# A change to a kernel

A Trainium2 kernel in raw Bass. Each change is traced through the code before it is run; then its result is given, and at the end why.

## The inputs

From the reference program:

~~~python
kernel_name = 'mk_adj_resnorm_d4_adj_r2_c8d3b8'
~~~

The reference program's inputs, by name, type and shape:

~~~text
x: float32 [8192, 64]
adj: float32 [8192, 8192]
L0_gnn_W: float32 [64, 64]
L1_gnn_t: float32 [1]
L2_gnn_W_weight: float32 [64, 64]
L2_gnn_W_bias: float32 [64]
L3_gnn_W_gat: float32 [64, 64]
L3_gnn_a_gat: float32 [128, 1]
L3_gnn_w_ih_e: float32 [192, 128]
L3_gnn_w_hh_e: float32 [192, 64]
L3_gnn_b_ih_e: float32 [192]
L3_gnn_b_hh_e: float32 [192]
L3_gnn_w_ih_n: float32 [192, 64]
L3_gnn_w_hh_n: float32 [192, 64]
L3_gnn_b_ih_n: float32 [192]
L3_gnn_b_hh_n: float32 [192]
~~~

## The kernel

This version passes the check below. Parts that the changes do not touch are left out, as marked.

~~~python
from collections import namedtuple
from contextlib import ExitStack
import concourse.bass as bass
from concourse import mybir
F32 = mybir.dt.float32
BF16 = mybir.dt.bfloat16
F16 = mybir.dt.float16
F8 = mybir.dt.float8e4
I32 = mybir.dt.int32
ALU = mybir.AluOpType
ACT = mybir.ActivationFunctionType
AX = mybir.AxisListType
P = 128
N = 8192
D = 64
ROWS = 8
SB = N // ROWS
Q = 4
KK = SB // P // Q
G = SB // P
TILES = N // P
HALF = 512
H_SCALE = 4096.0
L_SCALE = 2048.0
CQ = 32
# ... lines 26 to 28 left out
SLOPE = 0.2
SLOTS = 19
ACC_SLOT = 13
LATE_SLOT = 14
PT_SLOT = 16
SIGN_SLOTS = 4
LEFT_BANKS = 4
KEPT_FROM = 4
Visit = namedtuple("Visit", "n sweep row col kind layer half")
LAST_ROWS = [(3, (2, 1, 3, 0), None), (0, (0,), None), (2, (2, 1, 0), None), (1, (1, 0), None),
             (4, (0, 1, 2, 3, 4), None), (5, (0, 1, 2, 3, 4, 5), None), (6, (0, 1, 2, 3, 4, 5, 6), None),
             (7, (0, 6, 2, 4), 0), (7, (6, 0, 2, 4), 1)]
CELLS = [(p, (half or 0) * (G // 2), G if half != 0 else G // 2) for p, (_, _, half) in enumerate(LAST_ROWS)]
# ... lines 42 to 47 stand in the diff
    def visit(sweep, row, col, kind, layer=None, half=None):
        out.append(Visit(len(out), sweep, row, col, kind, layer, half))
    for r in range(ROWS):
        late = 1 if r >= ROWS - 2 else max(r - 1, 0)
# ... lines 52 to 90 left out
    for r, cols, half in LAST_ROWS:
# ... lines 92 to 94 left out
VISITS = order_of_visits()
FIRST_OF = {s: min(v.n for v in VISITS if v.sweep == s) for s in range(1, 6)}
IN_SWEEP = {s: [v for v in VISITS if v.sweep == s] for s in range(1, 6)}
# ... lines 98 to 187 left out
    mine = [t for t in SLOT if t < FIRST_OF[2] * Q and SLOT[t] in slots]
# ... lines 189 to 194 left out
SIGN_ROWS = [(4, r) for r in range(6, -1, -1)] + [(5, p) for p in range(len(LAST_ROWS))]
EXTRA_AFTER = FIRST_OF[5] + len(LAST_ROWS[0][1]) + len(LAST_ROWS[1][1]) - 1
def build(nc, adj, x_in, diag_in, w0, w2t, b2, wg, wgt, a_gat, wihe, whhe, bihe, bhhe, wihn, whhn, bihn, bhhn, out):
    ctx = ExitStack()
    with ctx:
        def sb(name, shape, dt=F32):
            return ctx.enter_context(nc.sbuf_tensor(name, shape, dt))
        def pb(name, shape):
            return ctx.enter_context(nc.psum_tensor(name, shape, F32))
        def sem(name):
            return ctx.enter_context(nc.semaphore(name))
        X = sb("X", [P, TILES, 2 * D])
        ring = sb("ring", [P, SLOTS, KK, SB])
        signs = sb("signs", [P, SIGN_SLOTS, KK, SB], F8)
        scanned = signs[:, :, :, :].rearrange("p s k i -> p (s k i)").bitcast(F16).rearrange("p (s k i) -> p s k i", s=2, k=KK)
        PT = ring[:, PT_SLOT:PT_SLOT + 2, :, :].rearrange("p s k i -> p (s k i)").rearrange("p (r i) -> p r i", r=ROWS)
        acc = ring[:, ACC_SLOT, :, :]
        EH = ring[:, 5, 0, :].rearrange("p (g c) -> p g c", g=G)
        ET = ring[:, 5, 1, :].rearrange("p (g c) -> p g c", g=G)
        gates = ring[:, 6:8, :, :].rearrange("p s k i -> p (s k i)").rearrange("p (g n c) -> p g n c", g=G, n=2)
        H = ring[:, 8:10, :, :].rearrange("p s k i -> p (s k i)").bitcast(F16).rearrange("p (t c) -> p t c", t=TILES)
        ST = ring[:, 10:14, :, :].rearrange("p s k i -> p (s k) i")
        late = ring[:, LATE_SLOT, :, :].rearrange("p k i -> p (k i)")
        v, w, z = [late[:, n * HALF:n * HALF + HALF].rearrange("p (g c) -> p g c", g=G) for n in range(3)]
        U = late[:, 3 * HALF:4 * HALF]
        later = ring[:, LATE_SLOT + 1, :, :].rearrange("p k i -> p (k i)")
        shifted = later[:, 0:HALF]
# ... lines 222 to 232 stand in the diff
        root_out = sb("root_out", [P, G])
        dinv = sb("dinv", [P, TILES])
        diag = sb("diag", [P, TILES])
        sign_count = sb("sign_count", [P, TILES])
        neg_count = sb("neg_count", [P, TILES])
        neg_sum = sb("neg_sum", [P, 1])
        any_neg = sb("any_neg", [1, 1], I32)
        ident = sb("ident", [P, P])
        off_diag = sb("off_diag", [P, P])
        ones = sb("ones", [P, 1])
        ones_8 = sb("ones_8", [P, CQ], F8)
        fold_count = sb("fold_count", [P, 2])
        both0 = sb("both0", [P, P])
        both2 = sb("both2", [P, P])
        both_g = sb("both_g", [P, P])
        stack_g = sb("stack_g", [P, D])
        turn_by = {2: both0[:, :], 3: ident[:, :], 4: both2[:, :], 5: both_g[:, :]}
        wgt_sb = sb("wgt_sb", [D, D])
        a_sb = sb("a_sb", [D, 2])
        score_w = sb("score_w", [P, 2])
        cnt = sb("cnt", [P, 3, TILES])
        some = sb("some", [P, 2, TILES])
        none = sb("none", [P, 2, TILES])
        ee = sb("ee", [P, 4, G])
        ex = sb("ex", [P, 3, G])
        fs = sb("fs", [P, 3, G])
# ... lines 259 to 263 left out
        mid = pb("mid", [P, SB])
# ... lines 265 to 283 left out
        def gate_bank(u, g):
            if u < LAST_CELL:
                return mid[:, g % 2 * HALF:g % 2 * HALF + HALF]
            return (tail[:, 0:HALF], tail[:, HALF:SB], even[:, HALF:SB], odd[:, HALF:SB])[g - CELLS[u][1]]
# ... lines 288 to 296 left out
        late_loaded = sem("late_loaded")
# ... lines 298 to 326 left out
        sp_made = sem("sp_made")
# ... lines 328 to 333 left out
        e_made = sem("e_made")
        sums_turned = sem("sums_turned")
        e_shifted = sem("e_shifted")
        exp_made = sem("exp_made")
        eh_built = sem("eh_built")
        et_made = sem("et_made")
# ... lines 340 to 345 stand in the diff
        edge_rz_made = sem("edge_rz_made")
        edge_cand_ready = sem("edge_cand_ready")
        edge_cand_made = sem("edge_cand_made")
# ... lines 349 to 369 left out
            return (hi, lo) if sweep == 3 else (lo, hi)
        def halves(sweep):
            lo, hi = slice(0, HALF), slice(HALF, SB)
# ... lines 373 to 378 stand in the diff
        @block.sync
        def _(sp):
            waited = {}
            def wait(semaphore, name, n):
                if n > waited.get(name, 0):
                    sp.wait_ge(semaphore, n)
                    waited[name] = n
            held = {}
            def load(vis):
                for q in range(Q):
# ... lines 389 to 398 left out
                    elif s == ACC_SLOT:
# ... lines 400 to 405 left out
                    else:
                        at = (vis.row * ROWS + vis.col) * Q + q * KK
                        for j in range(KK):
                            sp.dma_start(tile_view(ring[:, s, :, :], vis)[:, j * KK:j * KK + KK, :],
                                         adj[at + j].rearrange("p (k i) -> p k i", k=KK)
                                         [:, :, vis.half * HALF:vis.half * HALF + HALF]).then_inc(loaded[s], 16)
            for vis in VISITS[:EXTRA_AFTER + 1]:
                load(vis)
                if vis.sweep == 1 and vis.n % ROWS == 1:
# ... lines 415 to 417 left out
                    sp.dma_start(x_stage[:, :], x_in[:, r * HALF:r * HALF + HALF]).then_inc(x_loaded[r], 16)
# ... lines 419 to 433 left out
            def store(u):
                p, g0, g1 = CELLS[u]
                at = slice(LAST_ROWS[p][0] * G + g0, LAST_ROWS[p][0] * G + g1)
                sp.wait_ge(y_ready, u + 1)
                sp.dma_start(out.rearrange("p (t c) -> p t c", t=TILES)[:, at, :], X[:, at, 0:D]).then_inc(stored, 16)
# ... lines 439 to 446 left out
            sp.wait_ge(stored, 16 * len(CELLS))
        @block.gpsimd
        def _(pool):
# ... lines 450 to 489 left out
            nc.gpsimd.memset(x_stage[:, :], 0.0).then_inc(late_zeroed, 1)
            pool.wait_ge(late_zeroed, 1)
            def put_late(dst, src):
                pool.dma_start(dst, src).then_inc(late_loaded, 16)
            put_late(b2_sb, b2.partition_broadcast(P))
            for n, (bih, bhh) in enumerate(((bihe, bhhe), (bihn, bhhn))):
                at = n * 4 * D
# ... lines 497 to 505 left out
            def fix(vis):
                for q in range(Q):
# ... lines 508 to 511 left out
                    for kk, at in diagonal_blocks(vis, q):
                        sub = tile_view(ring[:, SLOT[t], :, :], vis)[:, kk, at:at + P]
                        if vis.layer == 2:
                            last = nc.gpsimd.tensor_tensor(sub, sub, ident[:, :], ALU.add)
                        else:
                            last = nc.gpsimd.tensor_tensor(sub, sub, off_diag[:, :], ALU.mult)
                    last.then_inc(fixed, 1)
            for vis in IN_SWEEP[4]:
                if vis.kind == "alone":
                    fix(vis)
                if vis.n == visit_at(4, 2, 2):
                    pool.wait_ge(pe_used, PE_NO[END3])
                    pool.wait_ge(act_seen, ACT_END3)
                    nc.gpsimd.memset(ST[:, :, :], 0.0).then_inc(st_zeroed, 1)
# ... lines 526 to 533 left out
        def _(pe):
# ... lines 535 to 540 left out
            def product_alone(src, layer, k_tile, into, first):
                c = layer % 2 * D
                for kk in range(KK):
                    for h in range(2):
                        last = nc.tensor.matmul(into[h * D:h * D + D, :], X[:, k_tile + kk, c:c + D],
# ... lines 546 to 548 left out
            def product_half(src, k_tile, into, first):
                for kk in range(Q):
                    h = kk % 2
                    last = nc.tensor.matmul(into[h * D:h * D + D, :], X[:, k_tile + kk, D:2 * D], src[:, kk, :],
                                            start=first and kk < 2, stop=False, skip_group_check=True)
                return last
            def product_half_signs(src, k_tile, into, first):
                for kk in range(Q):
                    last = nc.tensor.matmul(into[:, 0:HALF], H[:, k_tile + kk, :], src[:, kk, :],
                                            start=first and kk == 0, stop=False, skip_group_check=True)
                return last
            def product_pair(src, k_tile, into, first):
                for h in range(2):
                    for kk in range(KK):
                        last = nc.tensor.matmul(into[:, h * HALF:h * HALF + HALF], X[:, k_tile + kk, :],
# ... lines 564 to 566 left out
            def add_own(row, into):
                for h in range(2):
                    for g in range(G // 2):
                        last = nc.tensor.matmul(into[h * D:h * D + D, g * P:g * P + P],
# ... lines 571 to 573 left out
            def counts(into, src, first):
                for half in range(2):
                    for kk in range(KK):
                        c = (2 * half + kk) * CQ
                        last = nc.tensor.matmul(into[c:c + CQ, :], ones_8[:, :], src[:, kk, half * HALF:half * HALF + HALF],
                                                start=first, stop=False, skip_group_check=True, tile_position=(0, c))
                return last
            def turn_counts(into):
                for t in range(G // 2):
                    last = nc.tensor.matmul(into[:, 2 * t:2 * t + 2], cnt_sb[:, t * P:t * P + P], fold_count[:, :],
                                            start=True, stop=True)
                return last
            def turn_sums(src, by):
                for t in range(G // 2):
                    last = nc.tensor.matmul(turned_halves[:, :, t, :], src[:, t * P:t * P + P], by, start=True, stop=True)
                return last
            def product_signs(src, k_tile, into, first):
                for kk in range(KK):
                    for h in range(2):
                        cols = slice(h * HALF, h * HALF + HALF)
                        last = nc.tensor.matmul(into[:, cols], H[:, k_tile + kk, :], src[:, kk, cols],
# ... lines 595 to 598 left out
            def kept_product(t, r, col):
                into = left_sums[r % LEFT_BANKS]
# ... lines 601 to 610 left out
            for r in range(ROWS):
# ... lines 612 to 634 left out
                if r == 0:
                    pe.wait_ge(weights_loaded, 16 * WEIGHT_LOADS)
                    for half in range(2):
                        for c in range(2):
                            last = nc.tensor.matmul(score_ps[half * D:half * D + D, c:c + 1], wgt_sb[:, :],
                                                    a_sb[:, (half + c) % 2:(half + c) % 2 + 1], start=True, stop=True)
                    last.then_inc(score_made, 1)
# ... lines 642 to 644 left out
                for g in range(G):
                    last = nc.tensor.matmul(turned_deg[:, g:g + 1], wide_tmp[:, g * P:g * P + P], ones[:, :],
                                            start=True, stop=True)
                last.then_inc(deg_turned, 1)
# ... lines 649 to 653 left out
            def turn_if_due(n, q):
# ... lines 655 to 659 left out
                if (sweep, row) in PAIR_ROWS:
                    pe.wait_ge(u_made, PAIR_ROWS.index((sweep, row)) + 1)
# ... lines 662 to 671 left out
            def alone(vis):
                a = ALONE_NO[vis.n]
                bank = ALONE_BANK[vis.n]
                into = alone_sums[bank]
# ... lines 676 to 682 left out
                for q in range(Q):
                    t = vis.n * Q + q
                    arrived(t)
                    product_alone(ring[:, SLOT[t], :, :], vis.layer, vis.col * G + q * KK, into, q == 0).then_inc(pe_used, 1)
                    turn_if_due(vis.n, q)
            def pair(vis):
# ... lines 689 to 691 left out
                into = pair_bank(*key)
# ... lines 693 to 700 left out
                for q in range(Q):
                    t = vis.n * Q + q
                    arrived(t)
                    product_pair(ring[:, SLOT[t], :, :], vis.col * G + q * KK, into, first and q == 0).then_inc(pe_used, 1)
                    turn_if_due(vis.n, q)
                if vis.sweep == 4:
                    rows_before = pr - PAIR_ROWS.index((4, 6))
                    if first and rows_before:
                        pe.wait_ge(lo_copied, rows_before)
                        pe.wait_ge(sp_made, rows_before)
# ... lines 711 to 730 left out
            def extra():
                pe.wait_ge(x_made[3], ROWS)
                pe.wait_ge(left_read, 1)
                pe.wait_ge(lo_copied, SIGN_ROWS.index((5, 0)) + 1)
                pe.wait_ge(sp_made, SIGN_ROWS.index((5, 0)) + 1)
# ... lines 736 to 738 left out
                for m in range(ROWS):
# ... lines 740 to 742 left out
                    for j in range(ROWS):
                        n = m * ROWS + j
                        k_tile = (m + j) % ROWS * G
                        for q in range(Q):
                            pe.wait_ge(neg_masked, n * Q + q + 1)
                            product_alone(ring[:, q, :, :], 3, k_tile + q * KK, neg_sums, j == 0 and q == 0)\
# ... lines 749 to 757 left out
            def cell_scores(u):
                p, g0, g1 = CELLS[u]
                r = LAST_ROWS[p][0]
                pe.wait_ge(sp_made, SIGN_ROWS.index((5, p)) + 1)
                if u:
                    pe.wait_ge(gates_read, gates_before(u))
                else:
                    pe.wait_ge(t_read, len(CHAINS))
                    pe.wait_ge(stack_made, 1)
                for g in range(g0, g1):
# ... lines 768 to 775 stand in the diff
                    pe.wait_ge(last_left_kept, 1)
                for t in range(G // 2):
                    mine = sums_home(p)[:, t * P:t * P + P]
                    if g1 - g0 == G:
                        last = nc.tensor.matmul(turned_halves[:, :, t, :], mine, both_g[:, :], start=True, stop=True)
                    else:
                        last = nc.tensor.matmul(turned[:, g0 + t, :], mine, stack_g[:, :], start=True, stop=True)
                last.then_inc(sums_turned, 1)
            def edge_gates(u, g, into):
# ... lines 785 to 793 stand in the diff
                for g in range(g0, G if u == LAST_BUT_ONE else g1):
                    last = nc.tensor.transpose(mid[:, g * P:g * P + P], EH[:, g, :], ident[:, :])
                last.then_inc(et_made, 1)
            def state_gates(g, into):
                nc.tensor.matmul(into[:, D:4 * D], ET[:, g, :], w_rest[:, 0:3 * D],
                                 start=False, stop=True, skip_group_check=True).then_inc(edges_made, 1)
            def node_gates(g, into):
                nc.tensor.matmul(into[:, 0:4 * D], EL[:, g - CELLS[LAST_CELL][1], :], w_rest[:, 3 * D:7 * D],
                                 start=True, stop=True, skip_group_check=True).then_inc(gates_made, 1)
            def cell_gates(u):
                p, g0, g1 = CELLS[u]
                pe.wait_ge(et_copied, u + 1)
                pe.wait_ge(late_loaded, 16 * LATE_LOADS)
# ... lines 807 to 814 stand in the diff
                src = tile_view(ring[:, SLOT[t], :, :], vis)
                if vis.half is None:
                    product_alone(src, 3, vis.col * G + q * KK, left_sums[p % 2], first and q == 0).then_inc(pe_used, 1)
# ... lines 818 to 835 left out
            def sign_sums_may_begin(p, first):
# ... lines 837 to 839 left out
                if first and p >= 1:
                    pe.wait_ge(lo_copied, SIGN_ROWS.index((5, p)) - 1)
                    pe.wait_ge(sp_made, SIGN_ROWS.index((5, p)) - 1)
            done = 0
            for p, (r, cols, half) in enumerate(LAST_ROWS):
                for c in cols:
                    vis = IN_SWEEP[5][done]
                    if done >= len(IN_SWEEP[5]) - 3:
                        break
                    first = c == cols[0]
# ... lines 850 to 860 left out
                    else:
                        for q in range(Q):
                            last_product(vis, p, q, first)
# ... lines 864 to 875 stand in the diff
                        with pe.If(flag > 0):
                            extra()
                        pe.nop()
                    for u, at in enumerate(CELL_AT):
# ... lines 880 to 886 stand in the diff
            mine = range(CELLS[LAST_CELL][1], G)
            for q in range(Q):
                last_sign_product(before, LAST_CELL, q, False)
                last_product(before, LAST_CELL, q, False)
                if q == 2:
                    cell_inputs(LAST_BUT_ONE)
            cell_gates(LAST_BUT_ONE)
# ... lines 894 to 907 left out
            cell_scores(LAST_CELL)
# ... lines 909 to 911 left out
            pe.wait_ge(sp_made, len(SIGN_ROWS))
# ... lines 913 to 922 left out
            pe.wait_ge(et_copied, len(CELLS))
# ... lines 924 to 926 left out
        def _(act):
# ... lines 928 to 941 left out
            def scan(t):
# ... lines 943 to 948 left out
                nc.scalar.activation(scanned[:, n % 2, :, :], ring[:, SLOT[t], :, :],
                                     ACT.Relu, scale=-1.0, accum_out=neg_seen[:, n:n + 1]).then_inc(act_seen, 1)
                act.drain()
            def copy_counts(r):
# ... lines 953 to 955 left out
                nc.scalar.copy(cnt_sb[:, :], count_sums[r % 2]).then_inc(cnt_copied, 1)
            def evict_left(r):
# ... lines 958 to 963 left out
                nc.scalar.copy(PT[:, r, :], left_sums[r % LEFT_BANKS]).then_inc(left_evicted, 1)
# ... lines 965 to 978 left out
            def copy_pair(sweep, row):
# ... lines 980 to 983 left out
                nc.scalar.copy(shifted[b, :], sums[a, moves]).then_inc(a_shifted, 1)
                act.wait_ge(u_made, PAIR_ROWS.index((sweep, row)) + 1)
                nc.scalar.copy(PT[a, row, :], sums[b, stays]).then_inc(pair_copied, 1)
            def copy_low(signs_done, sums):
                act.wait_ge(signs_used, signs_done)
                if lows[0]:
                    act.wait_ge(sp_made, lows[0])
                nodes = HALF if lows[0] >= len(SIGN_ROWS) - 2 else SB
# ... lines 992 to 1015 left out
            def extra():
                act.wait_ge(sp_made, SIGN_ROWS.index((5, 0)) + 1)
                for m in range(ROWS):
# ... lines 1019 to 1022 left out
                    nc.scalar.copy(U, neg_sums)
                    act.wait_ge(neg_signs_used, blocks)
                    nc.scalar.copy(cnt_sb[:, :], neg_counts).then_inc(neg_left_copied, 1)
                    nc.scalar.activation(wide_tmp[0:D, :], neg_signs[D:P, :], ACT.Copy,
                                         scale=1.0 / (H_SCALE * L_SCALE)).then_inc(neg_lo_copied, 1)
                    act.wait_ge(neg_m_made, m + 1)
# ... lines 1029 to 1034 stand in the diff
                nc.scalar.activation(ex[:, :, g0:g1], ex[:, :, g0:g1], ACT.Exp).then_inc(exp_made, 1)
            def cell_turned(u):
                p, g0, g1 = CELLS[u]
                if u == LAST_BUT_ONE:
                    g1 = G
                act.wait_ge(et_made, u + 1)
                nc.scalar.copy(ET[:, g0:g1, :].rearrange("p g c -> p (g c)"), mid[:, g0 * P:g1 * P])\
                    .then_inc(et_copied, 1)
# ... lines 1043 to 1048 stand in the diff
                p, g0, g1 = CELLS[u]
                act.wait_ge(cand_ready, u + 1)
                nc.scalar.activation(gates[:, g0:g1, :, 0:D], gates[:, g0:g1, :, 0:D], ACT.Tanh).then_inc(cand_made, 1)
            def cell_sqrt(u):
                p, g0, g1 = CELLS[u]
                act.wait_ge(var_ready, u + 1)
                nc.scalar.activation(final_root[:, g0:g1], final_in[:, g0:g1], ACT.Sqrt).then_inc(std_made, 1)
            done = 0
            for p, (r, cols, half) in enumerate(LAST_ROWS):
                for c in cols:
                    vis = IN_SWEEP[5][done]
                    for q in range(Q):
                        t = vis.n * Q + q
                        sign(t)
                        if q == 0 and p and c == cols[0]:
                            copy_low(SIGN_NO[t] - 1, last_signs[(p - 1) % 2])
                        roots_after(t)
                        for u, at in enumerate(CELL_AT):
                            if (done, q) == (at + 1, 1):
# ... lines 1068 to 1073 stand in the diff
                            cell_turned(LAST_BUT_ONE)
                        if (vis, q) == (IN_SWEEP[5][-2], 2):
                            cell_resets(LAST_BUT_ONE)
                        if (vis, q) == (IN_SWEEP[5][-2], 3):
                            cell_tanh(LAST_BUT_ONE)
                    if vis.n == EXTRA_AFTER:
                        act.wait_ge(flag_ready, 1)
                        flag = act.value_load(any_neg[0:1, 0:1], min_val=0, max_val=1)
                        with act.If(flag > 0):
                            extra()
                        act.nop()
                    for u, at in enumerate(CELL_AT):
                        if done == at + 2:
                            cell_sqrt(u)
                        if done == at:
                            cell_exp(u)
                        if done == at + 1:
                            cell_resets(u)
                    done += 1
            copy_low(SIGN_NO[last_tile(VISITS[-1].n)], last_signs[LAST_CELL % 2])
            cell_sqrt(LAST_BUT_ONE)
            cell_exp(LAST_CELL)
            p, g0, g1 = CELLS[LAST_CELL]
            act.wait_ge(pe_used, PE_NO[last_tile(VISITS[-1].n)])
            nc.scalar.copy(sums_home(p), left_sums[p % 2]).then_inc(last_left_kept, 1)
            act.wait_ge(et_made, len(CELLS))
            nc.scalar.copy(EL[:, :, :].rearrange("p g c -> p (g c)"), mid[:, g0 * P:g1 * P]).then_inc(et_copied, 1)
            act.wait_ge(edges_read, g1 - g0)
            nc.scalar.activation(gates[:, g0:g1, 0, D:3 * D], gates[:, g0:g1, 0, D:3 * D], ACT.Tanh, scale=0.5)\
                .then_inc(edge_rz_made, 1)
            act.wait_ge(gates_read, gates_before(len(CELLS)))
            nc.scalar.activation(gates[:, g0:g1, 1, D:3 * D], gates[:, g0:g1, 1, D:3 * D], ACT.Tanh, scale=0.5)\
                .then_inc(rz_made, 1)
            act.wait_ge(edge_cand_ready, 1)
            nc.scalar.activation(gates[:, g0:g1, 0, 0:D], gates[:, g0:g1, 0, 0:D], ACT.Tanh).then_inc(edge_cand_made, 1)
            act.wait_ge(cand_ready, len(CELLS))
            nc.scalar.activation(gates[:, g0:g1, 1, 0:D], gates[:, g0:g1, 1, 0:D], ACT.Tanh).then_inc(cand_made, 1)
            cell_sqrt(LAST_CELL)
        @block.vector
        def _(dve):
            V = nc.vector
            drained = [False]
            def wait(semaphore, n):
                if not drained[0]:
                    dve.drain()
                dve.wait_ge(semaphore, n)
                drained[0] = True
            def step(do, *operands, **options):
                if not drained[0]:
                    dve.drain()
                drained[0] = False
                return do(*operands, **options)
            def tt(o, a, b, op):
                return step(V.tensor_tensor, o, a, b, op)
            def ts(o, a, s1, s2, op0, op1=None):
                if s2 is None:
                    return step(V.tensor_scalar, o, a, s1, None, op0)
                return step(V.tensor_scalar, o, a, s1, s2, op0, op1)
# ... lines 1132 to 1138 left out
            def ask_root(value, s1, s2, op0, op1=None):
                ts(root_in[:, :], value, s1, s2, op0, op1).then_inc(root_asked, 1)
                asked[0] += 1
            def rsqrt(o, of, root_, spare):
                step(V.reciprocal, o, root_)
# ... lines 1144 to 1146 left out
            def layernorm(val, spare, o, meanwhile=None):
                total(stat[0][:, :], val)
                stt(val, wide(stat[0][:, :]), -1.0 / D, val, ALU.mult, ALU.add)
                tt(spare, val, val, ALU.mult)
                total(stat[1][:, :], spare)
                ask_root(stat[1][:, :], 1.0 / D, LN_EPS, ALU.mult, ALU.add)
# ... lines 1153 to 1155 left out
                rsqrt(stat[2][:, :], root_in[:, :], root_out[:, :], stat[3][:, :])
                return tt(o, val, wide(stat[2][:, :]), ALU.mult)
            def biases():
                wait(late_loaded, 16 * LATE_LOADS)
# ... lines 1160 to 1165 stand in the diff
                ask_root(stat[0][:, :], 2e-35, None, ALU.max)
            def finish_degrees(r):
                wait(root_given, r + 1)
                wait(x_placed, r + 1)
                rsqrt(stat[1][:, :], root_in[:, :], root_out[:, :], stat[3][:, :])
                ts(stat[2][:, :], stat[0][:, :], 0.0, None, ALU.is_gt)
                tt(dinv[:, tiles(r)], stat[1][:, :], stat[2][:, :], ALU.mult)
                tt(X[:, tiles(r), 0:D], X[:, tiles(r), D:2 * D], wide(dinv[:, tiles(r)]), ALU.mult)\
                    .then_inc(x_made[0], 1)
            def keep_counts(r):
                wait(cnt_turned, r + 1)
                step(V.tensor_copy, sign_count[:, tiles(r)].rearrange("p (h t) -> p h t", h=2),
# ... lines 1178 to 1180 left out
            for r in range(ROWS):
                for k, vis in enumerate(IN_SWEEP[1][r * ROWS:r * ROWS + ROWS]):
                    for q in range(Q):
                        t = vis.n * Q + q
                        arrived(t)
                        mine = ring[:, SLOT[t], :, :]
                        if (k, q) == (0, 0):
                            opening = mine
                        elif (k, q) == (0, 1):
                            step(V.tensor_tensor, acc, opening, mine, ALU.add).then_inc(dve_added, 2)
# ... lines 1191 to 1203 left out
                if r == 0:
                    step(V.tensor_copy, score_w[:, :], score_ps).then_inc(score_read, 1)
# ... lines 1206 to 1208 left out
            def evict_alone(vis):
# ... lines 1210 to 1218 left out
                else:
                    kept_layers.add((vis.layer, vis.row))
                    step(V.tensor_copy, kept, bank).then_inc(alone_evicted, 1)
            def gather_pair(sweep, row):
# ... lines 1223 to 1229 left out
                wait(a_shifted, PAIR_ROWS.index((sweep, row)) + 1)
                tt(U[b, :], shifted[b, :], PT[b, row, :], ALU.add).then_inc(u_made, 1)
                step(V.tensor_copy, PT[b, row, :], sums[b, moves]).then_inc(pair_read, 1)
                kept_layers.add((sweep - 1, row))
            def chain(sweep, row, meanwhile=None):
# ... lines 1235 to 1253 left out
                if sweep == 4:
                    tt(v[:, :, :], turned, b2_sb.unsqueeze(1).to_broadcast([P, G, D]), ALU.add).then_inc(t_read, 1)
# ... lines 1256 to 1273 left out
                    ts(low, z[:, :, :], L_SCALE, None, ALU.mult).then_inc(x_made[3], 1)
            def keep_signs(row):
# ... lines 1276 to 1279 left out
                stt(ST[0:D, row, :], sign_sums[0:D, :], 1.0 / H_SCALE, wide_tmp[0:D, :], ALU.mult, ALU.add)\
                    .then_inc(sp_made, 1)
# ... lines 1282 to 1293 left out
            for vis in VISITS[FIRST_OF[2]:FIRST_OF[5]]:
# ... lines 1295 to 1307 left out
                if ended == (3, 7):
                    wait(act_seen, ACT_END3)
                    total(neg_sum[:, :], neg_seen).then_inc(neg_summed, 1)
# ... lines 1311 to 1315 left out
            def extra():
                wait(x0_cleared, ROWS)
                wait(signs_used, SIGN_NO[last_tile(EXTRA_AFTER)])
                for m in range(ROWS):
                    for j in range(ROWS):
                        n = m * ROWS + j
                        for q in range(Q):
                            wait(neg_loaded[q], (n + 1) * 16)
                            mine = ring[:, q, :, :]
                            if j == 0:
                                for kk in range(KK):
                                    at = (q * KK + kk) * P
# ... lines 1328 to 1331 left out
                            ts(mine, mine, 0.0, None, ALU.min).then_inc(neg_masked, 1)
# ... lines 1333 to 1356 left out
            def end_row(p):
                r, _, half = LAST_ROWS[p]
                sums = last_signs[p % 2]
                last = last_tile(FIRST_OF[5] + sum(len(c) for _, c, _ in LAST_ROWS[:p + 1]) - 1)
                def keep_left():
                    wait(pe_used, PE_NO[last])
                    if half is None and (3, r) in kept_layers:
                        tt(PT[:, r, :], PT[:, r, :], left_sums[p % 2], ALU.add).then_inc(left_read, 1)
                    else:
                        step(V.tensor_copy, sums_home(p), left_sums[p % 2]).then_inc(left_read, 1)
                def keep_last_signs():
                    into = ST[0:D, r, :] if half is None else ST[0:D, r, half * HALF:half * HALF + HALF]
                    nodes = SB if half is None else HALF
                    wait(lo_copied, SIGN_ROWS.index((5, p)) + 1)
                    tt(into, into, wide_tmp[0:D, 0:nodes], ALU.add)
                    stt(into, sums[0:D, 0:nodes], 1.0 / H_SCALE, into, ALU.mult, ALU.add).then_inc(sp_made, 1)
                if p < LAST_CELL:
                    keep_left()
                keep_last_signs()
            def nodes(u):
                p, g0, g1 = CELLS[u]
                r = LAST_ROWS[p][0]
# ... lines 1379 to 1391 stand in the diff
                ts(e[:, 3, :], e[:, 3, :], NEG_INF, None, ALU.max)
                tt(x, e[:, 0:3, :], e[:, 3:4, :].to_broadcast([P, 3, mine.stop - mine.start]),
                   ALU.subtract).then_inc(e_shifted, 1)
            def less_lower(u):
                mine, own = nodes(u)
                wait(sums_turned, u + 1)
                tt(RP[:, mine, :], turned[:, mine, :], X[:, own, 0:D], ALU.subtract)
            def place_state(u):
                mine, own = nodes(u)
                if u == LAST_BUT_ONE:
                    mine, own = slice(0, G), tiles(LAST_ROWS[CELLS[u][0]][0])
                step(V.tensor_copy, EH[:, mine, D:2 * D], X[:, own, D:2 * D])
            def weights(u):
                mine, own = nodes(u)
                f, x = fs[:, :, mine], ex[:, :, mine]
                wait(exp_made, u + 1)
                tt(f, x, cnt[:, :, own], ALU.mult)
                tt(f[:, 0, :], f[:, 0, :], f[:, 1, :], ALU.add)
                tt(f[:, 0, :], f[:, 0, :], f[:, 2, :], ALU.add)
                step(V.reciprocal, f[:, 1, :], f[:, 0, :])
                tt(x[:, 0:2, :], x[:, 0:2, :], f[:, 1:2, :].to_broadcast([P, 2, mine.stop - mine.start]), ALU.mult)
                tt(w[:, mine, :], X[:, own, 0:D], wide(x[:, 1, :]), ALU.mult)
            def support(u):
                mine, own = nodes(u)
                tt(RP[:, mine, :], RP[:, mine, :], wide(ex[:, 0, mine]), ALU.mult)
                tt(EH[:, mine, 0:D], w[:, mine, :], RP[:, mine, :], ALU.add).then_inc(eh_built, 1)
            def softmax(u):
                shift_scores(u)
                less_lower(u)
                place_state(u)
                weights(u)
# ... lines 1423 to 1432 stand in the diff
                stt(mine[:, :, :, 3 * D:4 * D], mine[:, :, :, D:2 * D], 1.0, mine[:, :, :, 3 * D:4 * D], ALU.add, ALU.mult)
                stt(mine[:, :, :, 0:D], mine[:, :, :, 3 * D:4 * D], 0.5, mine[:, :, :, 0:D],
                    ALU.mult, ALU.add).then_inc(cand_ready, 1)
            def cells(u):
                mine, own = nodes(u)
                h = X[:, own, D:2 * D]
                vv, ww = v[:, mine, :], w[:, mine, :]
                s0, s1, s2, s3 = [t[:, mine] for t in stat]
                for n in range(2):
                    if n == (1 if u == LAST_CELL else 0):
                        wait(cand_made, u + 1)
                    cand = gates[:, mine, n, 0:D]
                    tt(vv, h, cand, ALU.subtract)
                    stt(vv, gates[:, mine, n, 2 * D:3 * D], 1.0, vv, ALU.add, ALU.mult)
                    stt(cand, vv, 0.5, cand, ALU.mult, ALU.add)
# ... lines 1448 to 1453 stand in the diff
                total(s1, ww)
                ts(final_in[:, mine], s1, 1.0 / D, LN_EPS, ALU.mult, ALU.add).then_inc(var_ready, 1)
            def finish(u):
                mine, own = nodes(u)
                wait(std_made, u + 1)
                rsqrt(stat[2][:, mine], final_in[:, mine], final_root[:, mine], stat[3][:, mine])
                tt(X[:, own, 0:D], v[:, mine, :], wide(stat[2][:, mine]), ALU.mult).then_inc(y_ready, 1)
            done = 0
            for p, (r, cols, half) in enumerate(LAST_ROWS):
                for c in cols:
# ... lines 1464 to 1470 stand in the diff
                    for u, at in enumerate(CELL_AT):
                        if done == at + 1:
# ... lines 1473 to 1478 stand in the diff
                            softmax(u)
# ... lines 1480 to 1485 stand in the diff
            weights(LAST_CELL)
            less_lower(LAST_CELL)
            support(LAST_CELL)
            mine, own = nodes(LAST_CELL)
            for g in range(mine.start, mine.stop):
                wait(edges_made, g - mine.start + 1)
                tt(gates[:, g, 0, :], gate_bank(LAST_CELL, g)[:, 0:4 * D], bias[:, 0:4 * D], ALU.add).then_inc(edges_read, 1)
            for g in range(mine.start, mine.stop):
                wait(gates_made, gates_before(LAST_CELL) + g - mine.start + 1)
                tt(gates[:, g, 1, :], node_bank(g)[:, 0:4 * D], bias[:, 4 * D:8 * D], ALU.add)\
                    .then_inc(gates_read, 1)
            for n, (made, ready) in enumerate(((edge_rz_made, edge_cand_ready), (rz_made, cand_ready))):
                cell = gates[:, mine, n, :]
                wait(made, len(CELLS) if n else 1)
                stt(cell[:, :, 3 * D:4 * D], cell[:, :, D:2 * D], 1.0, cell[:, :, 3 * D:4 * D], ALU.add, ALU.mult)
# ... lines 1501 to 1506 stand in the diff
def kernel(**inputs):
    import numpy as np
    import concourse.bacc as bacc
    from concourse.bass_utils import run_bass_kernel_spmd
    a = {k: np.asarray(val) for k, val in inputs.items()}
    adj = a["adj"].reshape(ROWS, SB, ROWS, Q, KK, P).transpose(0, 2, 3, 5, 4, 1)
    arrays = {
        "adj_t": np.ascontiguousarray(adj).reshape(ROWS * ROWS * Q, P, KK * SB),
# ... lines 1515 to 1538 left out
~~~

## The check

Each version is built for the chip and then run in the instruction-level simulator with its race detector on. The run must end, and the outputs must be finite and agree with the reference within bounds. A version can fail by a data race, a semaphore race, a deadlock, NaN or inf, wrong values, a read of memory that it has not written, or a refusal by the build. The simulator fills memory that was never written with NaN and refuses most reads of bytes that still belong to an earlier tile.

## Change 1, to the kernel above

~~~diff
--- before.py
+++ after.py
@@ -42,6 +42,7 @@
 LAST_CELL = len(CELLS) - 1
 CELL_AT = [5, 9, 13, 17, 21, 25, 29]
 LAST_BUT_ONE = LAST_CELL - 1
+TOGETHER = range(1, LAST_CELL)
 FIRST_ALONE = [(4, 6), (6, 7), (5, 7), (4, 7)]
 def order_of_visits():
     out = []
@@ -222,11 +223,17 @@
         bias = later[:, HALF:HALF + 8 * D]
         w_rest = later[:, 16 * D:23 * D]
         w_edge = later[:, 23 * D:26 * D]
-        b2_sb = later[:, 26 * D:27 * D]
-        neg_seen = later[:, 27 * D:31 * D]
+        w_both = later[:, 23 * D:26 * D + 2]
+        b2_sb = later[:, 27 * D:28 * D]
+        neg_seen = later[:, 28 * D:32 * D]
         wide_tmp = sb("wide_tmp", [P, SB])
-        cnt_sb = sb("cnt_sb", [P, HALF])
-        x_stage = sb("x_stage", [P, HALF])
+        cnt_and_x = sb("cnt_and_x", [P, SB])
+        cnt_sb = cnt_and_x[:, 0:HALF]
+        x_stage = cnt_and_x[:, HALF:SB]
+        EDGE = 3 * D + 2
+        edge_parts = [h[:, 0:4 * EDGE].rearrange("p (g c) -> p g c", g=4) for h in
+                      (ring[:, LATE_SLOT:LATE_SLOT + 2, :, :].rearrange("p s k i -> p (s k i)")[:, 3 * HALF:5 * HALF],
+                       cnt_and_x)]
         bias_state = x_stage[:, :].rearrange("p (n c) -> p n c", n=2)
         stat = [sb(f"stat{n}", [P, G]) for n in range(4)]
         root_in = sb("root_in", [P, G])
@@ -340,6 +347,10 @@
         et_copied = sem("et_copied")
         gates_made = sem("gates_made")
         gates_read = sem("gates_read")
+        score_placed = sem("score_placed")
+        edges_scored = sem("edges_scored")
+        edges_kept = sem("edges_kept")
+        edges_added = sem("edges_added")
         last_left_kept = sem("last_left_kept")
         edges_made = sem("edges_made")
         edges_read = sem("edges_read")
@@ -373,6 +384,10 @@
             return (hi, lo) if sweep == 3 else (lo, hi)
         def pair_bank(sweep, row):
             return pair_sums[PAIR_ROWS.index((sweep, row)) % 2]
+        def rounds_before(u):
+            return sum((CELLS[b][2] - CELLS[b][1]) // 2 for b in TOGETHER if b < u)
+        def edge_bank(k):
+            return mid[:, HALF:SB] if k in (0, 3) else mid[:, 0:HALF]
         def gates_before(u):
             return sum(g1 - g0 for _, g0, g1 in CELLS[:u])
         block = ctx.enter_context(nc.Block())
@@ -768,8 +783,25 @@
                     last = nc.tensor.matmul(mid[:, HALF + 2 * g:HALF + 2 * g + 2], ST[:, r, g * P:g * P + P],
                                             score_w[:, :], start=True, stop=True)
                 last.then_inc(e_made, 1)
+            def edges_and_scores(u, k):
+                p, g0, g1 = CELLS[u]
+                r = LAST_ROWS[p][0]
+                if k == 0:
+                    pe.wait_ge(sp_made, SIGN_ROWS.index((5, p)) + 1)
+                    pe.wait_ge(gates_read, gates_before(u))
+                    pe.wait_ge(late_loaded, 16 * LATE_LOADS)
+                    pe.wait_ge(score_placed, 1)
+                if k == 2:
+                    pe.wait_ge(edges_kept, rounds_before(u) + 2)
+                for j in range(2):
+                    g = g0 + 2 * k + j
+                    last = nc.tensor.matmul(edge_bank(k)[:, j * 4 * D:j * 4 * D + EDGE], ST[:, r, g * P:g * P + P], w_both,
+                                            start=True, stop=True)
+                last.then_inc(edges_scored, 1)
             def turn_last_sums(u):
                 p, g0, g1 = CELLS[u]
+                if u in TOGETHER:
+                    pe.wait_ge(edges_kept, rounds_before(u + 1))
                 if u < LAST_CELL:
                     pe.wait_ge(left_read, p + 1)
                 else:
@@ -785,9 +817,9 @@
                 r = LAST_ROWS[CELLS[u][0]][0]
                 nc.tensor.matmul(into[:, 0:3 * D], ST[:, r, g * P:g * P + P], w_edge,
                                  start=True, stop=False, skip_group_check=True)
-            def rest_gates(g, into):
+            def rest_gates(g, into, first):
                 nc.tensor.matmul(into[:, D:8 * D], ET[:, g, :], w_rest,
-                                 start=False, stop=True, skip_group_check=True).then_inc(gates_made, 1)
+                                 start=first, stop=True, skip_group_check=True).then_inc(gates_made, 1)
             def cell_inputs(u):
                 p, g0, g1 = CELLS[u]
                 pe.wait_ge(eh_built, u + 1)
@@ -807,8 +839,9 @@
                 for g in range(g0, g1):
                     if g >= g0 + 2:
                         pe.wait_ge(gates_read, gates_before(u) + g - g0 - 1)
-                    edge_gates(u, g, gate_bank(u, g))
-                    rest_gates(g, gate_bank(u, g))
+                    if u not in TOGETHER:
+                        edge_gates(u, g, gate_bank(u, g))
+                    rest_gates(g, gate_bank(u, g), u in TOGETHER)
             def last_product(vis, p, q, first):
                 t = vis.n * Q + q
                 arrived(t)
@@ -864,12 +897,20 @@
                         for u, at in enumerate(CELL_AT):
                             if done == at + 1:
                                 cell_gates(u)
+                        for u, at in enumerate(CELL_AT):
+                            if u in TOGETHER and done == at - 1:
+                                edges_and_scores(u, 0)
+                                edges_and_scores(u, 1)
+                            if u in TOGETHER and done == at:
+                                turn_last_sums(u)
                         if p == LAST_CELL and first:
-                            cell_scores(LAST_BUT_ONE)
-                            turn_last_sums(LAST_BUT_ONE)
+                            edges_and_scores(LAST_BUT_ONE, 0)
+                            edges_and_scores(LAST_BUT_ONE, 1)
                         sign_sums_may_begin(p, first)
                         for q in range(Q):
                             last_sign_product(vis, p, q, first)
+                        if p == LAST_CELL and first:
+                            turn_last_sums(LAST_BUT_ONE)
                     done += 1
                     if vis.n == EXTRA_AFTER:
                         flag = pe.value_load(any_neg[0:1, 0:1], min_val=0, max_val=1)
@@ -880,7 +921,10 @@
                         if done == at + 1:
                             cell_inputs(u)
                     for u, at in enumerate(CELL_AT):
-                        if done == at:
+                        if done == at and u in TOGETHER:
+                            edges_and_scores(u, 2)
+                            edges_and_scores(u, 3)
+                        elif done == at:
                             cell_scores(u)
                             turn_last_sums(u)
             before, but_one, end = IN_SWEEP[5][-3:]
@@ -1029,6 +1073,10 @@
                     nc.scalar.copy(ST[D:P, m, :], wide_tmp[0:D, :]).then_inc(neg_row_kept, 1)
                 act.wait_ge(neg_row_read, ROWS)
                 act.wait_ge(neg_row_kept, ROWS)
+            def keep_edges(u, k):
+                act.wait_ge(edges_scored, rounds_before(u) + k + 1)
+                nc.scalar.copy(edge_parts[k // 2][:, k % 2 * 2:k % 2 * 2 + 2, :],
+                               edge_bank(k).rearrange("p (j c) -> p j c", j=2)[:, :, 0:EDGE]).then_inc(edges_kept, 1)
             def cell_exp(u):
                 p, g0, g1 = CELLS[u]
                 act.wait_ge(e_shifted, u + 1)
@@ -1043,6 +1091,8 @@
             def cell_resets(u):
                 p, g0, g1 = CELLS[u]
                 act.wait_ge(gates_read, gates_before(u + 1))
+                if u in TOGETHER:
+                    act.wait_ge(edges_added, u)
                 nc.scalar.activation(gates[:, g0:g1, :, D:3 * D], gates[:, g0:g1, :, D:3 * D], ACT.Tanh, scale=0.5)\
                     .then_inc(rz_made, 1)
             def cell_tanh(u):
@@ -1068,6 +1118,15 @@
                                 cell_turned(u)
                             if (done, q) == (at + 2, 0):
                                 cell_tanh(u)
+                            if u in TOGETHER and (done, q) == (at - 1, 3):
+                                keep_edges(u, 0)
+                                keep_edges(u, 1)
+                            if u in TOGETHER and (done, q) == (at, 0):
+                                keep_edges(u, 2)
+                                keep_edges(u, 3)
+                        if (vis, q) == (IN_SWEEP[5][-4], 3):
+                            keep_edges(LAST_BUT_ONE, 0)
+                            keep_edges(LAST_BUT_ONE, 1)
                         if (vis, q) == (IN_SWEEP[5][-3], 0):
                             cell_exp(LAST_BUT_ONE)
                         if (vis, q) == (IN_SWEEP[5][-3], 3):
@@ -1160,6 +1219,7 @@
                 for n in range(2):
                     mine = bias[:, n * 4 * D:n * 4 * D + 4 * D]
                     tt(mine, mine, bias_state[:, n, :], ALU.add)
+                step(V.tensor_copy, w_both[:, 3 * D:EDGE], score_w[:, :]).then_inc(score_placed, 1)
             def ask_degrees(r):
                 wait(deg_turned, r + 1)
                 ts(stat[0][:, :], turned_deg, 1.0, None, ALU.add)
@@ -1379,13 +1439,20 @@
                 return slice(g0, g1), slice(r * G + g0, r * G + g1)
             def shift_scores(u):
                 mine, own = nodes(u)
-                raw = mid[:, HALF:HALF + 2 * G].rearrange("p (g n) -> p n g", n=2)[:, :, mine]
                 f, e, x = fs[:, :, mine], ee[:, :, mine], ex[:, :, mine]
-                wait(e_made, u + 1)
                 if u == 0:
                     wait(x0_cleared, ROWS)
-                ts(f[:, 0:2, :], raw, SLOPE, None, ALU.mult)
-                tt(e[:, 0:2, :], f[:, 0:2, :], raw, ALU.max)
+                if u in TOGETHER:
+                    wait(edges_kept, rounds_before(u + 1))
+                    for g in range(mine.start, mine.stop, 4):
+                        raw = edge_parts[g // 4][:, :, 3 * D:EDGE].rearrange("p g n -> p n g")
+                        ts(fs[:, 0:2, g:g + 4], raw, SLOPE, None, ALU.mult)
+                        tt(ee[:, 0:2, g:g + 4], fs[:, 0:2, g:g + 4], raw, ALU.max)
+                else:
+                    raw = mid[:, HALF:HALF + 2 * G].rearrange("p (g n) -> p n g", n=2)[:, :, mine]
+                    wait(e_made, 1 if u == 0 else 2)
+                    ts(f[:, 0:2, :], raw, SLOPE, None, ALU.mult)
+                    tt(e[:, 0:2, :], f[:, 0:2, :], raw, ALU.max)
                 tt(e[:, 0:2, :], e[:, 0:2, :], some[:, :, own], ALU.mult)
                 tt(e[:, 0:2, :], e[:, 0:2, :], none[:, :, own], ALU.add)
                 tt(e[:, 3, :], e[:, 0, :], e[:, 1, :], ALU.max)
@@ -1423,10 +1490,17 @@
                 support(u)
             def read_gates(u):
                 p, g0, g1 = CELLS[u]
+                c = D if u in TOGETHER else 0
                 for g in range(g0, g1):
                     wait(gates_made, gates_before(u) + g - g0 + 1)
-                    tt(gates[:, g, :, :].rearrange("p n c -> p (n c)"),
-                       gate_bank(u, g), bias, ALU.add).then_inc(gates_read, 1)
+                    tt(gates[:, g, :, :].rearrange("p n c -> p (n c)")[:, c:8 * D],
+                       gate_bank(u, g)[:, c:8 * D], bias[:, c:8 * D], ALU.add).then_inc(gates_read, 1)
+                if u in TOGETHER:
+                    for g in range(g0, g1, 4):
+                        edge, mine = edge_parts[g // 4], gates[:, g:g + 4, 0, :]
+                        tt(mine[:, :, 0:D], edge[:, :, 0:D], bias[:, 0:D].unsqueeze(1).to_broadcast([P, 4, D]), ALU.add)
+                        last = tt(mine[:, :, D:3 * D], mine[:, :, D:3 * D], edge[:, :, D:3 * D], ALU.add)
+                    last.then_inc(edges_added, 1)
             def candidates(u):
                 mine = gates[:, nodes(u)[0], :, :]
                 wait(rz_made, u + 1)
@@ -1448,6 +1522,10 @@
                 tt(vv, gates[:, mine, 0, 0:D], gates[:, mine, 1, 0:D], ALU.add)
                 tt(vv, vv, wide(diag[:, own]), ALU.mult)
                 tt(vv, vv, h, ALU.add)
+            def spread(u):
+                mine, own = nodes(u)
+                vv, ww = v[:, mine, :], w[:, mine, :]
+                s0, s1, s2, s3 = [t[:, mine] for t in stat]
                 total(s0, vv)
                 stt(vv, wide(s0), -1.0 / D, vv, ALU.mult, ALU.add)
                 tt(ww, vv, vv, ALU.mult)
@@ -1464,7 +1542,7 @@
                     if IN_SWEEP[5][done].n == EXTRA_AFTER:
                         take_flag()
                     done += 1
-                    if c == cols[-1] and p < LAST_CELL:
+                    if c == cols[-1] and p < LAST_CELL and p != LAST_CELL - 2:
                         end_row(p)
                     if c == cols[-1] and p == LAST_CELL - 1:
                         softmax(LAST_BUT_ONE)
@@ -1473,6 +1551,9 @@
                             read_gates(u)
                             candidates(u)
                             cells(u)
+                            if u == LAST_BUT_ONE - 2:
+                                end_row(LAST_CELL - 2)
+                            spread(u)
                             finish(u)
                     for u, at in enumerate(CELL_AT):
                         if done == at:
@@ -1480,6 +1561,7 @@
             read_gates(LAST_BUT_ONE)
             candidates(LAST_BUT_ONE)
             cells(LAST_BUT_ONE)
+            spread(LAST_BUT_ONE)
             end_row(LAST_CELL)
             finish(LAST_BUT_ONE)
             shift_scores(LAST_CELL)
@@ -1501,6 +1583,7 @@
                 stt(cell[:, :, 0:D], cell[:, :, 3 * D:4 * D], 0.5, cell[:, :, 0:D], ALU.mult, ALU.add).then_inc(ready, 1)
             wait(edge_cand_made, 1)
             cells(LAST_CELL)
+            spread(LAST_CELL)
             finish(LAST_CELL)
 WEIGHT_LOADS = 9
 LATE_LOADS = 13
~~~

### Trace

**Step 1. The hunks.**
- `TOGETHER = range(1, LAST_CELL)`. `LAST_ROWS` has 9 entries, so this is cells 1..7.
- `later` is repacked: `w_both` is added, `b2_sb` and `neg_seen` move. `cnt_sb` and `x_stage` become halves of `cnt_and_x`. `edge_parts` is two views.
- New semaphores: `score_placed`, `edges_scored`, `edges_kept`, `edges_added`.
- Helpers `rounds_before` and `edge_bank` (both halves of `mid`).
- PE: `edges_and_scores`, a wait in `turn_last_sums`, a `first` flag on `rest_gates`, edge matmuls dropped for cells 1..7, new call points.
- ACT: `keep_edges`, its call points, an `edges_added` wait in `cell_resets`.
- DVE: `biases` fills two columns of `w_both`; `shift_scores` and `read_gates` use `edge_parts`; `cells` is split into `cells` and `spread`; `end_row(LAST_CELL - 2)` moves between the two for `u == LAST_BUT_ONE - 2`.

**Step 2. Layout.** KK = 1024/128/4 = 2, so `later` has 2048 columns. `w_both` is 1472..1666, `b2_sb` 1728..1792, `neg_seen` 1792..2048. There is no overlap, and the last ends exactly at the slot end. EDGE = 194, and four groups take 776 columns. `edge_parts[0]` is columns 1536..2312 of the slot pair: `U` and the first 264 columns of `shifted`, ending before `bias` at 2560. `edge_parts[1]` is `cnt_and_x` 0..776, over `cnt_sb` and part of `bias_state`. `bias_state` is last read in `biases`, and `score_placed` follows it on DVE after a drain. PE waits `score_placed` before the first edge round, and ACT waits `edges_scored`. Of `U`, `cnt_sb` and `shifted`, the printed late users are `extra()` after visit 4 and the pair sweeps, both earlier. The homes of `EL`, `RP` and `sums_home` are left out.

**Step 3. Matmul shapes.** In `edges_and_scores`, j = 0 writes bank columns 0..194 and j = 1 writes 256..450. Both have `start=True`. The second clears only the has_written bits of the bank, not data, as the Trainium skill's PSUM page states, and each is a one-matmul group. `rest_gates` with `start=True` writes columns 64..512; `read_gates` reads from `c = D`. Columns 0..64 are not read for cells 1..7. The missing part arrives by `edge[:, :, 0:D] + bias[:, 0:D]` and `mine[D:3D] += edge[D:3D]`. The arithmetic closes.

**Step 4. First joint cell, u = 1, at = 9.** PE iteration 8 issues rounds 0 and 1, after `gates_read` >= 8 (cell 0 was read at DVE done = 6). ACT at (8, 3) copies both, giving `edges_kept` = 2. PE after iteration 8 issues rounds 2 and 3 behind `edges_kept` >= 2; round 2 reuses the lower bank of round 1 and round 3 the upper bank of round 0, both copied. ACT at (9, 0) copies them, giving 4. PE iteration 9 runs `turn_last_sums` behind `edges_kept` >= 4, and DVE `shift_scores(1)` waits for 4 too. For cell 0, `e_made` is 1; for cell 8 it is 2, since only these two call `cell_scores`. The counts agree.

**Step 5. Can ACT overwrite `edge_parts` while DVE reads it for the previous cell?** `keep_edges(2, 0)` is at (12, 3). ACT passed `cell_resets(1)` at the end of visit 10, with `act.wait_ge(edges_added, u)`, u = 1. DVE's last read of the part increments that semaphore. Closed. The same holds for cell 7: `cell_resets(6)` is at the end of visit 30 and the copy is at visit 32.

**Step 6. Where do the rows end?** The visit counts are 4, 1, 3, 2, 5, 6, 7, 4, 4, cumulatively 4, 5, 8, 10, 15, 21, 28, 32, 36. Row p = 6 is visits 21..27, and p = 7 begins with visit 28. Formerly `end_row(6)` ran on DVE at done = 28, after all of cell 5. Now it is skipped there and runs for u = 7 - 2 = 5, whose at is 25, when DVE done = 26. DVE order is now `read_gates(5)`, `candidates(5)`, `cells(5)`, `end_row(6)`, `spread(5)`, `finish(5)`.

**Step 7. What does `end_row(6)` wait for?** `keep_left` waits `pe_used` for visit 27's last tile. `keep_last_signs` has `wait(lo_copied, SIGN_ROWS.index((5, p)) + 1)`. `SIGN_ROWS` holds seven sweep-4 rows first, so the index is 13 and the wait is for 14. The copy for row p is made by ACT at `if q == 0 and p and c == cols[0]: copy_low(SIGN_NO[t] - 1, last_signs[(p - 1) % 2])`. For row 6 that is p = 7, visit 28, q = 0. The increment's own line is left out, but the count fits: 7 in sweep 4, one at each of p = 1..8, one at the end, 16 = `len(SIGN_ROWS)`. Number 14 is the call at p = 7.

**Step 8. Can ACT reach visit 28?** At the end of each visit ACT runs `if done == at + 2: cell_sqrt(u)`, with `done` still the index of the current visit. For u = 5 this is done = 27. `cell_sqrt` begins with `act.wait_ge(var_ready, u + 1)`, so it needs 6. Each cell increments `var_ready` once, now in `spread`. Cells 0..4 give 5; the sixth is in `spread(5)`, which DVE issues after `end_row(6)`.

The circle is then:
- ACT at the end of visit 27 waits `var_ready` >= 6;
- that increment stands behind DVE's `end_row(6)`;
- `end_row(6)` waits `lo_copied` >= 14;
- ACT makes that at visit 28, behind its own wait.

**Step 9. Does anything break the circle?** The wait needs another source of `var_ready`: the only printed increment is `ts(final_in...).then_inc(var_ready, 1)`, now in `spread`. The instructions before it do proceed: `cell_tanh(5)` at (27, 0) needs `cand_ready` = 6, which `candidates(5)` gives before `end_row(6)`, and `cells(5)` gets its `cand_made`. PE can finish visit 27, so `keep_left` passes. Then DVE halts in `keep_last_signs`. ACT runs one in-order stream, so `copy_low` cannot pass `cell_sqrt(5)`. Before the change `var_ready` = 6 was raised before `end_row(6)`, so no circle existed.

**Step 10. Remaining places.** `edges_and_scores(6, 0)` at PE iteration 28 waits `sp_made` for row 6, which never comes, so PE also stops. For cell 7, rounds 0 and 1 need `sp_made` from `end_row(7)` at DVE done = 32, and `turn_last_sums(7)` follows visit 32's sign products, while ACT copies at (32, 3). That would order properly if reached. At the tail, `spread(7)` comes before `end_row(8)`, so the same circle does not arise there.

**Step 11. Weighing.** The new buffers and PSUM rounds are ordered by the printed waits. The moved `end_row(6)` makes a cycle between ACT and DVE at visits 27 and 28 that holds on every schedule and depends on no data. No earlier fault was found. The forecast is that the run stops there with ACT, DVE and then PE waiting.

Verdict before the run: it deadlocks (chance of passing: 4 in 100).

### Result

The version deadlocked.

~~~text
DeadlockException: Deadlock detected!
simulate(): machine quiescent with 15 timeline(s) still parked — deadlock:
  Core 0: ACT waits for DVE, DVE waits for ACT.
  The program has branches, so an instruction said to be still to come may never run.
  Core 0: ACT is stuck at I-16695 (Activation, kernel.py:1105): var_ready (Sem192) is 5 and must be >= 6. DVE I-21515 (TensorScalarPtr, kernel.py:1184) w
~~~

## Trying a fix

Steps 7 to 9 found it: ACT's `var_ready` is 5 and must be >= 6 in `cell_sqrt(5)`, while `end_row(6)` holds DVE before `spread(5)`; the message cuts off DVE's part. `spread(5)` must come first; `finish(5)` may stay behind, as at the tail.

~~~diff
--- before.py
+++ after.py
@@ -1552,7 +1552,7 @@
                             candidates(u)
                             cells(u)
+                            spread(u)
                             if u == LAST_BUT_ONE - 2:
                                 end_row(LAST_CELL - 2)
-                            spread(u)
                             finish(u)
                     for u, at in enumerate(CELL_AT):
~~~

`spread(5)` now raises `var_ready` to 6 before DVE waits for `lo_copied` >= 14, so ACT passes visit 27 and makes that copy at visit 28. No count or space changes. `finish(5)` still follows `end_row(6)`, so a left-out store of cell 5 ahead of visit 28's loads could close a new circle. Left-out homes of `RP` and `EL` could also hide a race once cells 6 and 7 run. Both look less likely than a pass. Chance of passing: 82 in 100.

The patched version passed the check.

The pass confirms the order `spread(5)`, `end_row(6)`, `finish(5)` in the simulator, though the patched version was not run on a chip. The patch cures the fault. It gives up only the place of `end_row(6)` ahead of `spread(5)`; that call still precedes `finish(5)`. The forecast's risks over the store of cell 5 and the homes of `RP` and `EL` rested on left-out lines, and none showed. No other place needs mending.

## Why change 1 failed

The deciding rule, from the code, is that each engine's stream passes its waits in order, so a signal cannot be given from behind a wait that needs that signal first. Before the change, `cells(5)` raised the sixth `var_ready` ahead of `end_row(6)`, which protected these lines. The Trainium skill's debugging page names unsatisfiable semaphore waits as a cause of hangs, so a chip would hang too; not run.

The trace in hindsight. Steps 6 to 8 decided it, and they hold: row 6 ends with visit 27, the copy that `end_row(6)` needs comes at visit 28, and ACT wants the sixth `var_ready` between the two. Step 7's count of `lo_copied` rested on a left-out increment line inside `copy_low`, and fits the 16 rows. Step 10's halt of PE at iteration 28 agrees with the printed waits, but the printed part of the message does not show it. The failing run did not settle the layout and bank checks of steps 2 to 5; the patched version, which leaves those lines unchanged, passed the simulator.

To carry over. When a block that waits on another engine is moved ahead of an increment, find where that engine waits for the increment and check that this place comes after the signal the moved block needs.
